# A change to a kernel

A Trainium2 kernel in Tile for eight cores. Each change is traced through the code before it is run; then its result is given, and at the end why.

## The inputs

From the reference program:

~~~python
kernel_name = 'mk_sandwich_d2_jaxref_r8_1e046e'
~~~

The reference program's inputs, by name, type and shape, before any split over the cores:

~~~text
L0_attn_x: bfloat16 [2, 512, 256]
L0_attn_wq: bfloat16 [256, 256]
L0_attn_wk: bfloat16 [64, 256]
L0_attn_wv: bfloat16 [64, 256]
L0_attn_wo: bfloat16 [256, 256]
L0_ffn_W1: bfloat16 [1024, 256]
L0_ffn_W2: bfloat16 [256, 1024]
L0_ffn_W3: bfloat16 [1024, 256]
L1_attn_Wk: bfloat16 [256, 256]
L1_attn_bk: bfloat16 [256]
L1_attn_Wv: bfloat16 [256, 256]
L1_attn_bv: bfloat16 [256]
L1_attn_Wr: bfloat16 [256, 256]
L1_attn_br: bfloat16 [256]
L1_attn_Wo: bfloat16 [256, 256]
L1_attn_bo: bfloat16 [256]
L1_attn_tmk: bfloat16 [256]
L1_attn_tmv: bfloat16 [256]
L1_attn_tmr: bfloat16 [256]
L1_attn_u: bfloat16 [256]
L1_attn_w: bfloat16 [256]
L1_ffn_gate_w: bfloat16 [256, 32]
L1_ffn_wg: bfloat16 [32, 256, 96]
L1_ffn_wu: bfloat16 [32, 256, 96]
L1_ffn_wd: bfloat16 [32, 96, 256]
L1_ffn_sg: bfloat16 [256, 704]
L1_ffn_su: bfloat16 [256, 704]
L1_ffn_sd: bfloat16 [704, 256]
L1_ffn_seg: bfloat16 [256, 1]
~~~

## The kernel

This version passes the check below.

~~~python
import ml_dtypes
import numpy as np
from contextlib import ExitStack
import concourse.bass as bass
import concourse.tile as tile
from concourse import mybir
from concourse.masks import make_identity
F32 = mybir.dt.float32
BF = mybir.dt.bfloat16
I32 = mybir.dt.int32
F16 = mybir.dt.float16
ENG = mybir.EngineType
NF = 3776
ACT = mybir.ActivationFunctionType
ALU = mybir.AluOpType
AX = mybir.AxisListType
GROUPS = [list(range(8))]
EPS = 1e-5
def input_shard_spec():
    all8 = (("core_a", "core_b", "hbm"), None)
    spec = {n: all8 for n in ("L0_ffn_W1", "L0_ffn_W3", "L0_ffn_W2", "L1_attn_Wk", "L1_attn_Wv", "L1_attn_Wr", "L1_attn_Wo")}
    spec["L0_attn_x"] = ("core_a", None, None)
    return spec
def _hadamard(n):
    h = np.ones((1, 1), np.float32)
    while h.shape[0] < n:
        h = np.block([[h, h], [h, -h]])
    return h
def kernel(tc: tile.TileContext, ins: dict, outs: list) -> None:
    nc = tc.nc
    v, a, g, t, sy = nc.vector, nc.scalar, nc.gpsimd, nc.tensor, nc.sync
    out = outs[0]
    es = ExitStack()
    with es:
        es.enter_context(tc.manual_schedule(engines={ENG.PE, ENG.Activation, ENG.DVE, ENG.SP, ENG.Pool}))
        sb = es.enter_context(tc.sbuf_pool(name="sb", bufs=1))
        wk2 = es.enter_context(tc.sbuf_pool(name="wk2", bufs=2))
        ps = es.enter_context(tc.psum_pool(name="ps", bufs=1))
        def S(shape, dt=BF, name=None):
            return sb.tile(shape, dt, name=name)
        def PG(shape, dt=F32):
            return ps.tile(shape, dt, name="pg", tag="g", bufs=4)
        def PS2(shape, dt=F32):
            return ps.tile(shape, dt, name="ps2", tag="s", bufs=2)
        x_sb = S([128, 4, 256], BF, "x_sb")
        xv = ins["L0_attn_x"][0, :, :].rearrange("(n p) d -> p n d", p=128)
        wkv_n = S([128, 256], BF, "wkv_n")
        def load_nat(name, nm, ob, eng=sy):
            tl = S([128, ob, ins[name].shape[1]], BF, nm)
            eng.dma_start(tl[:], ins[name][:, :].rearrange("(o p) i -> p o i", p=128))
            return tl
        sy.dma_start(x_sb[:, 0:2, :], xv[:, 0:2, :])
        sy.dma_start(x_sb[:, 2:4, :], xv[:, 2:4, :])
        wq_n = load_nat("L0_attn_wq", "wq_n", 2)
        sy.dma_start(wkv_n[0:64, :], ins["L0_attn_wk"][:, :])
        sy.dma_start(wkv_n[64:128, :], ins["L0_attn_wv"][:, :])
        w13_n = S([128, 2, 256], BF, "w13_n")
        sy.dma_start(w13_n[:, 0, :], ins["L0_ffn_W1"][:, :])
        sy.dma_start(w13_n[:, 1, :], ins["L0_ffn_W3"][:, :])
        w2_n = S([32, 1024], BF, "w2_n")
        sy.dma_start(w2_n[:], ins["L0_ffn_W2"][:, :])
        wt_n = S([32, 4, 256], BF, "wt_n")
        for i, nm in enumerate(("Wk", "Wv", "Wr", "Wo")):
            sy.dma_start(wt_n[:, i, :], ins["L1_attn_" + nm][:, :])
        had_d = nc.inline_tensor((_hadamard(128) / 32.0).astype(ml_dtypes.bfloat16))
        had = S([128, 128], BF, "had")
        sy.dma_start(had[:], had_d[:, :])
        cols = {}
        def load_col(nm, eng=sy):
            c = S([128, 2], BF, "c_" + nm)
            eng.dma_start(c[:], ins["L1_attn_" + nm][:].rearrange("(k p) -> p k", p=128))
            cols[nm] = c
        for nm in ("tmk", "tmv"):
            load_col(nm)
        wo_n = load_nat("L0_attn_wo", "wo_n", 2)
        bo_r = S([1, 256], BF, "bo_r")
        bz_r = S([3, 256], BF, "bz_r")
        bv_r = S([1, 256], BF, "bv_r")
        gw = S([128, 2, 33], BF, "gw")
        wgs = S([128, 32, 2, 96], BF, "wgs")
        wus = S([128, 32, 2, 96], BF, "wus")
        sgs = S([128, 2, 704], BF, "sgs")
        sus = S([128, 2, 704], BF, "sus")
        wds = S([128, 30, 256], BF, "wds")
        def load_exp(dst, nm, qs=range(4)):
            srcw = ins[nm][:, :, :].rearrange("e (p k) f -> p e (k f)", k=2)
            for q in range(4):
                if q in qs:
                    sy.dma_start(dst[:, 8 * q:8 * q + 8, :, :].rearrange("p e k f -> p e (k f)"), srcw[:, 8 * q:8 * q + 8, :])
        load_exp(wgs, "L1_ffn_wg")
        xr0 = S([128, 256], BF, "xr0")
        js = sy.partition_id() % 4
        for m in range(4):
            sy.dma_start(xr0[32 * m:32 * m + 32, :], ins["L0_attn_x"][0, bass.ds(js * 32 + 128 * m, 32), :])
        def small_loads():
            for nm in ("tmr", "w", "br"):
                load_col(nm, g)
            g.dma_start(bo_r[:], ins["L1_attn_bo"][:].unsqueeze(0))
            for i, nm in enumerate(("u", "bk", "w")):
                g.dma_start(bz_r[i:i + 1, :], ins["L1_attn_" + nm][:].unsqueeze(0))
            g.dma_start(sgn[:], sgn_d[:, :])
            g.dma_start(bv_r[:], ins["L1_attn_bv"][:].unsqueeze(0))
            g.dma_start(gw[:, :, 0:32], ins["L1_ffn_gate_w"][:, :].rearrange("(p k) e -> p k e", k=2))
            g.dma_start(gw[:, :, 32:33], ins["L1_ffn_seg"][:, :].rearrange("(p k) e -> p k e", k=2))
        def late_loads():
            sy.dma_start(sgs[:], ins["L1_ffn_sg"][:, :].rearrange("(p k) f -> p k f", k=2))
            sy.dma_start(sus[:], ins["L1_ffn_su"][:, :].rearrange("(p k) f -> p k f", k=2))
            load_exp(wus, "L1_ffn_wu", range(2))
        def last_loads():
            sdv, wdv = ins["L1_ffn_sd"], ins["L1_ffn_wd"][:, :, :].rearrange("e f d -> (e f) d")
            sy.dma_start(wds[:, 0:5, :], sdv[0:640, :].rearrange("(n p) d -> p n d", p=128))
            sy.dma_start(wds[0:64, 5, :], sdv[640:704, :])
            sy.dma_start(wds[64:128, 5, :], wdv[0:64, :])
            for n0, n1 in ((0, 8), (8, 16), (16, 23)):
                sy.dma_start(wds[:, 6 + n0:6 + n1, :],
                             wdv[64 + 128 * n0:64 + 128 * n1, :].rearrange("(n p) d -> p n d", p=128))
                if n0 == 0:
                    load_exp(wus, "L1_ffn_wu", [3])
            sy.dma_start(wds[0:64, 29, :], wdv[3008:3072, :])
        a.preload_act_table_set("natural_log_exp_and_others")
        ident = S([128, 128], BF, "ident")
        make_identity(nc, ident[:])
        tri = S([128, 128], BF, "tri")
        g.memset(tri[:], 60000.0)
        g.affine_select(out=tri[:], in_=tri[:], compare_op=ALU.is_ge, fill=0.0, base=0,
                        pattern=[[1, 128]], channel_multiplier=-1)
        blk = S([128, 4], F32, "blk")
        g.memset(blk[:], 0.0)
        for r in range(4):
            g.memset(blk[32 * r:32 * r + 32, r:r + 1], 1.0)
        hz = S([128, 32], F32, "hz")
        g.memset(hz[:], 1.0)
        g.memset(hz[:, 0:8:4], 0.0)
        wqT = S([128, 2, 8, 128], BF, "wqT")
        g.memset(wqT[:, :, 4:8, :], 0.0)
        Pb = [[S([128, 8, 128], F16, f"Pa{i}"), S([128, 8, 128], F16, f"Pb{i}"), S([128, 8, 160], F16, f"Pc{i}"), S([128, 8, 128], F16, f"Pd{i}")] for i in range(2)]
        wkT = S([128, 2, 2, 128], BF, "wkT")
        V9 = S([128, 4, 8, 9], F16, "V9")
        onesf = S([128, 128], F32, "onesf")
        ones1 = S([1, 128], BF, "ones1")
        sgn_d = nc.inline_tensor(np.repeat(np.array([[1.0], [1.0], [-1.0]], np.float32), 128, axis=1).astype(ml_dtypes.bfloat16))
        sgn = S([3, 128], BF, "sgn")
        epst = S([128, 1], F32, "epst")
        sums = S([128, 4], F32, "sums")
        hr = S([128, 72], F16, "hr")
        C = S([128, 2, 40], F32, "C")
        D = S([128, 2, 8, 33], F32, "D")
        E1 = S([128, 8, 33], F32, "E1")
        zer = S([128, 512], BF, "zer")
        v.memset(zer[:], 0.0)
        v.memset(epst[:], EPS)
        hl = S([128, 2], F32, "hl")
        v.memset(hl[:], 0.0)
        v.memset(hl[0:64, 0:1], 1.0)
        v.memset(hl[64:128, 1:2], 1.0)
        v.memset(hr[:, 0:8], 0.0)
        v.memset(C[:], 0.0)
        v.memset(D[:, :, :, 0], 0.0)
        v.memset(E1[:, :, 0], 0.0)
        v.memset(wkT[:], 0.0)
        v.memset(wqT[:, :, 0:4, :], 0.0)
        v.memset(onesf[:], 1.0)
        v.memset(ones1[:], 1.0)
        v.memset(V9[:], 1.0)
        pid = v.partition_id()
        j = pid % 4
        b4 = (pid // 4) * 4
        isel = S([128, 160], F16, "isel")
        v.tensor_copy(isel[:, 0:128], ident[:])
        v.tensor_copy(isel[:, 128:160], ident[:, bass.ds(j * 32, 32)])
        id16 = isel[:, 0:128]
        ajunk = S([128, 512], BF, "ajunk")
        for P in Pb:
            g.memset(P[1][:, :, 0:32], 0.0)
            g.memset(P[2][:, :, 0:64], 0.0)
            g.memset(P[3][:, :, 0:96], 0.0)
        def warm(n, cols_=512):
            pw = PG([128, 512], F32)
            for _ in range(n):
                t.matmul(pw[:, 0:cols_], lhsT=zer[:, 0:128], rhs=zer[:, 0:cols_], start=True, stop=True)
        def small(nm):
            return wk2.tile([128, 1], F32, name=nm)
        def rsq(var, eps, tag):
            l = small(tag + "l")
            r = small(tag + "r")
            a.activation(l[:], var, ACT.Ln, bias=eps)
            a.activation(r[:], l[:], ACT.Exp, scale=-0.5)
            return r
        def stats(src, tag):
            st = wk2.tile([128, 6], F32, name=tag + "st")
            mv = wk2.tile([128, 2], F32, name=tag + "mv")
            v.bn_stats(st[:], src)
            v.bn_aggr(mv[:], st[:])
            return mv
        def ln_pair(py, xc, vx1, eps, neps, tag):
            mv = stats(py, tag)
            junk = wk2.tile([128, 256], F32, name="junk")
            c2 = small(tag + "c2")
            v.scalar_tensor_tensor(junk[:], py, 2.0 / 256, xc, ALU.mult, ALU.mult, accum_out=c2[:])
            yc = wk2.tile([128, 256], F32, name="yc")
            v.tensor_scalar(yc[:], py, mv[:, 0:1], None, ALU.subtract)
            l = small(tag + "l")
            r = small(tag + "r")
            rsqr = small(tag + "rr")
            a.activation(l[:], mv[:, 1:2], ACT.Ln, bias=eps)
            a.activation(r[:], l[:], ACT.Exp, scale=-0.5)
            a.activation(rsqr[:], l[:], ACT.Exp, scale=-1.0)
            s1 = small(tag + "s1")
            v.scalar_tensor_tensor(s1[:], c2[:], r[:], vx1, ALU.mult, ALU.add)
            l2 = small(tag + "l2")
            r2 = small(tag + "r2")
            a.activation(l2[:], rsqr[:], ACT.Ln, scale=neps, bias=s1[:])
            a.activation(r2[:], l2[:], ACT.Exp, scale=-0.5)
            xcn = S([128, 256], F32, tag + "xc")
            v.scalar_tensor_tensor(xcn[:], yc[:], r[:], xc, ALU.mult, ALU.add)
            xh = S([128, 256], F16, tag + "xh")
            v.tensor_scalar(xh[:], xcn[:], r2[:], None, ALU.mult)
            v2 = S([128, 1], F32, tag + "v2")
            v.scalar_tensor_tensor(v2[:], rsqr[:], neps, s1[:], ALU.mult, ALU.add)
            v.tensor_scalar(v2[:], v2[:], 1.0, None, ALU.add)
            return xh, xcn, v2
        def to_feature_major(src, dst, step=False, eng=None):
            p = PG([128, 2, 128], F16)
            for k in range(2):
                in_ = src[:, k:256:2] if step else src[:, k * 128:(k + 1) * 128]
                t.transpose(p[:, k, :], in_, id16)
            if eng is v:
                v.tensor_copy(dst, p[:])
            else:
                a.copy(dst, p[:])
        mv4 = S([128, 4, 2], F32, "mv4")
        xh = S([128, 4, 256], F16, "xh")
        xT = S([128, 2, 4, 160], F16, "xT")
        wvT = S([128, 2, 64], BF, "wvT")
        Ksb = S([128, 2, 512], BF, "Ksb")
        Qsb = S([128, 2, 4, 128], BF, "Qsb")
        pt = {}
        def ap_kb(kb):
            v.tensor_scalar(xh[:, kb, :], x_sb[:, kb, :], mv4[:, kb, 0:1], rs4[:, kb:kb + 1], ALU.subtract, ALU.mult)
        def tr_kb(kb):
            if kb < 2:
                ptile.append(PS2([128, 2, 512], F32))
            p = (ptile[kb][:, 0] if kb < 2 else PG([128, 512], F32))[:, 0:320].rearrange("p (k f) -> p k f", k=2)
            for k in range(2):
                t.matmul(p[:, k, :], lhsT=xh[:, kb, k * 128:(k + 1) * 128], rhs=isel[:], start=True, stop=True)
            pt[kb] = p
        def ev(kb, eng):
            (v.tensor_copy if eng is v else a.copy)(xT[:, :, kb, :], pt[kb])
        def k_evac(s, p, b0, b1):
            return v.tensor_scalar(Ksb[:, s, 128 * b0:128 * b1], p[:, 0:128 * (b1 - b0)], kb1[:], None, ALU.add)
        def k_proj(s, b0, b1):
            p = PG([128, 512], F32)
            for k in range(2):
                k_mm(s, p, k, b0, b1)
            return p
        def k_mm(s, p, k, b0, b1):
            n = 128 * (b1 - b0)
            return t.matmul(p[:, 0:n].rearrange("p (b c) -> p b c", c=128), lhsT=wkT[:, k, s, :], rhs=xT[:, k, b0:b1, 0:128],
                            start=(k == 0), stop=(k == 1))
        def q_proj(s, eng):
            p = PG([128, 4, 128], F32)
            for gg in range(4):
                for k in range(2):
                    t.matmul(p[:, gg, :].rearrange("p (m r) -> p m r", r=32), lhsT=wqT[:, k, 4 * s + gg, :],
                             rhs=xT[:, k, :, 128:160], start=(k == 0), stop=(k == 1))
            (a.copy if eng is a else eng.tensor_copy)(Qsb[:, s, :, :], p[:])
        kb1 = S([128, 1], F32, "kb1")
        v.tensor_reduce(kb1[:], ident[:, 8:128:32], axis=AX.X, op=ALU.add)
        mask = S([128, 32], F16, "mask")
        v.tensor_copy(mask[:], tri[:, bass.ds(j * 32, 32)])
        pw = PG([128, 6, 128], BF)
        ptile = []
        def w_tr(i, src):
            for k in range(2):
                t.transpose(pw[:, 2 * i + k, :], src[:, k * 128:(k + 1) * 128], ident[:])
        def wq_sign(s):
            for k in range(2):
                a.activation(wqT[:, k, 4 * s:4 * s + 4, :].rearrange("p g (r w) -> p r g w", w=32)[:, :, :, 0:8],
                             pw[:, 2 * s + k, :].rearrange("p (r g d) -> p r g d", g=4, d=8), ACT.Sign)
        def bn(kb):
            st = wk2.tile([128, 6], F32, name="st4", bufs=4)
            v.bn_stats(st[:], x_sb[:, kb, :])
            return st
        lr = S([128, 4], F32, "lr")
        rs4 = S([128, 4], F32, "rs4")
        def rsq2(k0):
            a.activation(lr[:, k0:k0 + 2], mv4[:, k0:k0 + 2, 1], ACT.Ln, bias=epst[:])
            a.activation(rs4[:, k0:k0 + 2], lr[:, k0:k0 + 2], ACT.Exp, scale=-0.5)
        warm(7)
        wqf = wq_n[:].rearrange("p o i -> p (o i)")
        for k0 in (0, 2):
            sts = [bn(k0), bn(k0 + 1)]
            for i in range(2):
                v.bn_aggr(mv4[:, k0 + i, :], sts[i][:])
        rsq2(0)
        a.activation(ajunk[:], wqf, ACT.Abs, accum_out=sums[:, 0:1])
        rsq2(2)
        w_tr(0, wq_n[:, 0])
        w_tr(1, wq_n[:, 1])
        w_tr(2, wkv_n)
        a.activation(ajunk[:, 0:256], wkv_n[:], ACT.Abs, accum_out=sums[:, 3:4])
        for kb in range(4):
            ap_kb(kb)
            tr_kb(kb)
            if kb == 0:
                a.activation(wkT[:].rearrange("p k s (r w) -> p k (s r) w", w=32)[:, :, :, 0:8],
                             pw[:, 4:6, 0:64].rearrange("p k (h d) -> p k h d", d=8), ACT.Sign)
                wq_sign(0)
                ev(0, a)
            if kb == 2:
                ev(2, a)
        v.tensor_scalar(sums[:, 1:3], hl[:], sums[:, 3:4], None, ALU.mult)
        ev(1, v)
        ev(3, v)
        psm = ptile[0][:, 1, 0:4]
        t.matmul(psm[:, 0:3], lhsT=onesf[:], rhs=sums[:, 0:3], start=True, stop=True)
        p13 = ptile[1][:, 1, 0:256].bitcast(BF).rearrange("p (w k f) -> p w k f", w=2, k=2)
        for w in range(2):
            for k in range(2):
                t.transpose(p13[:, w, k, :], w13_n[:, w, k * 128:(k + 1) * 128], ident[:])
        scl = S([128, 4], F32, "scl")
        v.tensor_scalar(scl[:, 1:3], psm[:, 1:3], 1.0 / 16384, EPS, ALU.mult, ALU.max)
        v.tensor_scalar(scl[:, 0:1], psm[:, 0:1], 1.0 / 65536, EPS, ALU.mult, ALU.max)
        esc = S([128, 1], F32, "esc")
        v.scalar_tensor_tensor(esc[:], scl[:, 0:1], float(1.0 / np.sqrt(8.0)), scl[:, 1:2], ALU.mult, ALU.mult)
        wq_sign(1)
        a.activation(wvT[:], pw[:, 4:6, 64:128], ACT.Sign)
        k_evac(0, k_proj(0, 0, 1), 0, 1)
        q_proj(0, a)
        snd = S([128, 1152], BF, "snd")
        rcv = S([128, 8, 1152], BF, "rcv")
        s13 = snd[:, 0:512].rearrange("p (w k f) -> p w k f", w=2, k=2)
        s2 = snd[:, 512:768].bitcast(F16)
        s4 = snd[:, 768:1152].rearrange("p (i k f) -> p i k f", i=6, k=2)
        v.tensor_copy(s13, p13)
        k_evac(0, k_proj(0, 1, 4), 1, 4)
        tms = S([128, 4, 2], F32, "tms")
        for i, nm in enumerate(("tmk", "tmv")):
            g.tensor_copy(tms[:, 2 * i, :], cols[nm][:])
            g.tensor_scalar(tms[:, 2 * i + 1, :], cols[nm][:], -1.0, 1.0, ALU.mult, ALU.add)
        q_proj(1, a)
        def v_proj():
            p = PG([128, 4, 64], F32)
            for kb in range(4):
                for k in range(2):
                    t.matmul(p[:, kb, :], lhsT=xT[:, k, kb, 0:128], rhs=wvT[:, k, :], start=(k == 0), stop=(k == 1))
            v.tensor_copy(V9[:, :, :, 0:8], p[:].rearrange("p n (h d) -> p n h d", d=8))
        fill = []
        xc0 = S([128, 256], F32, "xc0")
        mv0 = S([128, 2], F32, "mv0")
        epsa = S([128, 1], F32, "epsa")
        nepsa = S([128, 1], F32, "nepsa")
        vxe0 = S([128, 1], F32, "vxe0")
        st_x = S([128, 6], F32, "st_x")
        def f_res2():
            v.bn_aggr(mv0[:], st_x[:])
            v.tensor_scalar(xc0[:], xr0[:], mv0[:, 0:1], None, ALU.subtract)
            v.tensor_scalar(vxe0[:], mv0[:, 1:2], 1.0 + EPS, None, ALU.add)
        def f_voA():
            v.tensor_reduce(sums[:, 3:4], wo_n[:].rearrange("p o i -> p (o i)"), axis=AX.X, op=ALU.add,
                            apply_absolute_value=True)
        def f_vo():
            p = PG([128, 1], F32)
            t.matmul(p[:], lhsT=onesf[:], rhs=sums[:, 3:4], start=True, stop=True)
            vo = S([128, 2], F32, "vo")
            yield lambda: None
            yield lambda: v.tensor_scalar(scl[:, 3:4], p[:], 1.0 / 65536, EPS, ALU.mult, ALU.max)
            yield lambda: v.tensor_tensor(vo[:, 0:1], scl[:, 2:3], scl[:, 3:4], ALU.mult)
            yield lambda: v.reciprocal(vo[:, 1:2], vo[:, 0:1])
            yield lambda: v.tensor_scalar(epsa[:], vo[:, 1:2], vo[:, 1:2], EPS, ALU.mult, ALU.mult)
            yield lambda: v.tensor_scalar(nepsa[:], vo[:, 1:2], vo[:, 1:2], -EPS, ALU.mult, ALU.mult)
        vo_ops = f_vo()
        def f_vo1():
            for op in vo_ops:
                op()
                break
        w2f = [S([128, 8, 32], F32 if i < 3 else F16, f"w2f{i}") for i in range(4)]
        def f_w2():
            p = PG([128, 8, 32], BF)
            for hi in range(8):
                t.transpose(p[:, hi, :], w2_n[:, hi * 128:(hi + 1) * 128], ident[0:32, 0:32])
            v.tensor_copy(w2f[0][:], p[:])
            for i, d in enumerate((4, 2, 1)):
                cv = w2f[i][:].rearrange("p (x two d) f -> p x two d f", two=2, d=d)
                nv = w2f[i + 1][:].rearrange("p (x two d) f -> p x two d f", two=2, d=d)
                if d == 4:
                    A_, B_, C_, D_ = cv[:, 0, 0], cv[:, 0, 1], nv[:, 0, 0], nv[:, 0, 1]
                else:
                    A_, B_, C_, D_ = cv[:, :, 0], cv[:, :, 1], nv[:, :, 0], nv[:, :, 1]
                g.tensor_tensor(C_, A_, B_, ALU.add)
                g.tensor_tensor(D_, A_, B_, ALU.subtract)
        def f_w2h():
            p = PG([128, 256], F32)
            t.matmul(p[:], lhsT=had[:], rhs=w2f[3][:].rearrange("p a b -> p (a b)"), start=True, stop=True)
            v.tensor_copy(s2, p[:])
        def f_wt():
            p = PG([128, 4, 2, 32], BF)
            for w in range(4):
                for k in range(2):
                    t.transpose(p[:, w, k, :], wt_n[:, w, k * 128:(k + 1) * 128], ident[0:32, 0:32])
            for w in range(2):
                v.tensor_tensor(s4[:, 2 * w:2 * w + 2], p[:, w].unsqueeze(1).to_broadcast([128, 2, 2, 32]),
                                tms[:, 2 * w:2 * w + 2, :].unsqueeze(3).to_broadcast([128, 2, 2, 32]), ALU.mult)
            v.tensor_copy(s4[:, 4:6], p[:, 2:4])
        w2c = S([128, 2], F32, "w2c")
        brf = S([128, 2], F32, "brf")
        tmr = S([128, 2], F32, "tmr")
        def consts():
            g.tensor_scalar(w2c[:], cols["w"][:], 2.0, None, ALU.mult)
            g.tensor_copy(brf[:], cols["br"][:])
            g.tensor_copy(tmr[:], cols["tmr"][:])
        def f_send():
            with tc.collective(replica_groups=GROUPS, shared_outs=[rcv[:]], sems=1) as cc:
                (rs,) = cc.sems
                inc = cc.remote_dma_broadcast_einops(rcv[:], snd[:], remote_sem=rs, repeat="R p f -> S p R f")
                cc.wait_inc(rs, inc, acquire=[rcv[:]])
            sy.dma_start(gate[:], rcv[0:1, 7, 1150:1152])
            late_loads()
            small_loads()
            consts()
        gate = S([1, 2], BF, "gate")
        def W13(w, k, hb):
            return rcv[:, hb, (2 * w + k) * 128:(2 * w + k + 1) * 128]
        def W2P(hi):
            return rcv[:, :, 512 + 32 * hi:512 + 32 * hi + 32].bitcast(F16)
        wts = S([128, 10, 256], BF, "wts")
        def f_wts():
            g.tensor_copy(wts[:].rearrange("p i (r f) -> p r i f", r=8),
                          rcv[:, :, 768:1088].rearrange("p r (i f) -> p r i f", f=32))
        def WTl(i, k, h):
            return wts[:, 2 * i + k, h * 128:(h + 1) * 128]
        def WTr(i, k):
            o = 768 + (2 * i + k) * 32
            return rcv[:, :, o:o + 32]
        po = {}
        groups = [(s, rp) for s in range(2) for rp in range(2)]
        items = [(gi, it) for gi in range(4) for it in ((0, 1, 2), (0, 2, 1))[gi % 2]]
        sc_t = {}
        parts = [[(0, 0, 128)], [(1, 32, 96)], [(2, 64, 64), (3, 96, 32)]]
        def score_ops(n, pss):
            gi, it = items[n]
            s, rp = groups[gi]
            o = 0
            w = sum(x_[2] for x_ in parts[it])
            for kb, q0, nq in parts[it]:
                for r2 in range(2):
                    r = 2 * rp + r2
                    yield lambda r2=r2, r=r, o=o, kb=kb, nq=nq, q0=q0: t.matmul(
                        pss[:, r2, 0:4 * w].rearrange("p (g q) -> p g q", g=4)[:, :, o:o + nq],
                        lhsT=Ksb[32 * r:32 * r + 9, s, kb * 128:(kb + 1) * 128],
                        rhs=Qsb[32 * r:32 * r + 9, s, :, q0:128],
                        start=True, stop=True, tile_position=(32 * r, 0))
                o += nq
        def scores(n):
            sc_t[n] = PS2([128, 2, 512], F32)
            for op in score_ops(n, sc_t[n]):
                op()
        def exp_op(n, pss, b=None):
            gi, it = items[n]
            w = (128, 96, 96)[it]
            P = Pb[gi % 2 if b is None else b][it]
            o = (0, 32, 64)[it]
            return a.activation(P[:, :, o:o + w].rearrange("p (r g) q -> p r g q", r=2),
                                pss[:, :, 0:4 * w].rearrange("p r (g q) -> p r g q", g=4), ACT.Exp, scale=esc[:])
        def mask_ops(n, b=None):
            gi, it = items[n]
            b = gi % 2 if b is None else b
            P = Pb[b][it]
            o = (0, 32, 64)[it]
            pairs = [(P[:, :, o:o + 32], P[:, :, o:o + 32])]
            if it == 2:
                pairs.append((Pb[b][3][:, :, 96:128], P[:, :, 128:160]))
            for d, src in pairs:
                yield lambda d=d, src=src: v.tensor_tensor(d, src, mask[:].unsqueeze(1).to_broadcast([128, 8, 32]), ALU.min)
        def av_ops(n, pov, b=None):
            gi, it = items[n]
            s, rp = groups[gi]
            b = gi % 2 if b is None else b
            P = Pb[b][it]
            for h in range(8):
                r, gg = 2 * rp + h // 4, h % 4
                if it < 2:
                    mats = [(P[:, h, :], it)]
                else:
                    mats = [(P[:, h, 0:128], 2), (Pb[b][3][:, h, :], 3)]
                for lh, kb in mats:
                    yield lambda lh=lh, kb=kb, r=r, gg=gg, h=h: t.matmul(
                        pov[:, r, gg, :], lhsT=lh, rhs=V9[:, kb, 4 * s + r, :], start=(n % 6 == 0 and h == 0),
                        stop=(n % 6 == 5 and h == 7))
        def av(n):
            s = groups[items[n][0]][0]
            if n % 6 == 0:
                po[s] = ps.tile([128, 4, 4, 9], F32, name="po", tag="g", bufs=4)
            for op in av_ops(n, po[s]):
                op()
        at = S([128, 2, 16, 8], F16, "at")
        atT = S([128, 2, 128], F16, "atT")
        pat = {}
        rec = S([128, 2, 16], F32, "rec")
        def norm_ops(s, pov):
            pv_ = pov.rearrange("p r g e -> p (r g) e")
            yield lambda: v.reciprocal(rec[:, s], pv_[:, :, 8])
            yield lambda: v.tensor_tensor(at[:, s], pv_[:, :, 0:8], rec[:, s].unsqueeze(2).to_broadcast([128, 16, 8]), ALU.mult)
        def norm(s):
            for op in norm_ops(s, po[s][:]):
                op()
        def at_t(s):
            return t.transpose(pat[0][:, s, :], at[:, s].rearrange("p h d -> p (h d)"), id16)
        def norm_t(s):
            if s == 0:
                pat[0] = PG([128, 2, 128], F16)
            at_t(s)
        mxb = S([128, 4], BF, "mxb")
        pqk = S([128, 2], F32, "pqk")
        m1 = S([1, 1], F32, "m1")
        fi = S([1, 1], F32, "fi")
        pbd = {}
        def f_mx(i):
            src = Ksb[:, i % 2, :] if i < 2 else Qsb[:, i % 2, :, :].rearrange("p g q -> p (g q)")
            v.tensor_reduce(mxb[:, i:i + 1], src, axis=AX.X, op=ALU.max, apply_absolute_value=True)
        def f_pqk():
            v.tensor_tensor(pqk[:], mxb[:, 0:2], mxb[:, 2:4], ALU.mult)
        def f_bound1():
            pbd[0] = PG([1, 2, 4], F32)
            for s in range(2):
                t.matmul(pbd[0][:, s, :], lhsT=pqk[:, s:s + 1], rhs=blk[:], start=True, stop=True)
        def f_bound2():
            v.tensor_reduce(m1[:], pbd[0][:].rearrange("p s r -> p (s r)"), axis=AX.X, op=ALU.max)
            v.tensor_scalar(fi[:], m1[:], esc[0:1, :], None, ALU.mult)
        LIMIT = int(np.float32(10.0).view(np.int32))
        Mk = S([128, 512], F32, "Mk")
        mx = S([128, 2, 4, 4], F32, "mx")
        Lm = S([128, 128], BF, "Lm")
        def sequence(name, flag, body, tiles):
            chain = tc.alloc_semaphore("chain_" + name)
            n_ = [0]
            def seq(eng, ins_fn):
                eng.wait_ge(chain, n_[0])
                ins_fn().then_inc(chain, 1)
                n_[0] += 1
            with tc.If(flag > LIMIT):
                done = {}
                with tc.tile_critical(name=name, done=done):
                    body(seq)
                    done[(chain, n_[0])] = tiles
        def row_max():
            pslow = PG([128, 512], F32)
            def body(seq):
                for kb in range(4):
                    seq(v, lambda: v.memset(Lm[:], 0.0))
                    if kb:
                        seq(v, lambda: v.memset(Lm[:, 0:32 * kb], -1e30))
                    seq(v, lambda: v.tensor_scalar(Lm[:, 32 * kb:32 * kb + 32], mask[:], 0.5, -1e30, ALU.is_lt, ALU.mult))
                    seq(t, lambda: t.matmul(pslow[:, 0:128], lhsT=Lm[:], rhs=ident[:], start=True, stop=True))
                    seq(v, lambda: v.tensor_copy(Mk[:, kb * 128:(kb + 1) * 128], pslow[:, 0:128]))
                for s in range(2):
                    for r in range(4):
                        for gg in range(4):
                            seq(t, lambda: t.matmul(pslow[:], lhsT=Qsb[32 * r:32 * r + 9, s, gg, :],
                                                    rhs=Ksb[32 * r:32 * r + 9, s, :], start=True, stop=True,
                                                    tile_position=(32 * r, 0)))
                            seq(v, lambda: v.tensor_tensor(pslow[:], pslow[:], Mk[:], ALU.add))
                            seq(v, lambda: v.tensor_reduce(mx[:, s, r, gg:gg + 1], pslow[:], axis=AX.X, op=ALU.max))
                for s in range(2):
                    for gg in range(4):
                        seq(v, lambda: v.memset(Lm[:], 0.0))
                        seq(v, lambda: v.tensor_scalar(Lm[:, 8:128:32], mx[:, s, :, gg], -1.0, None, ALU.mult))
                        seq(t, lambda: t.matmul(pslow[:, 0:128], lhsT=Lm[:], rhs=ident[:], start=True, stop=True))
                        seq(v, lambda: v.tensor_tensor(Qsb[:, s, gg, :], Qsb[:, s, gg, :], pslow[:, 0:128], ALU.add))
                for op in score_ops(6, sc_t[6]):
                    seq(t, op)
            flag = nc.values_load(fi[0:1, 0:1].bitcast(I32), engines=[ENG.PE, ENG.DVE])
            sequence("rowmax", flag, body, [Qsb, Ksb, mx, Mk, Lm, pslow, ident, mask, sc_t[6]])
        redo_flag = []
        def f_flag():
            redo_flag.append(nc.values_load(fi[0:1, 0:1].bitcast(I32), engines=[ENG.PE, ENG.DVE, ENG.Activation]))
        def redo():
            pslow = PG([128, 4, 4, 9], F32)
            pss = PS2([128, 2, 512], F32)
            def body(half):
                def run(seq):
                    for n in range(3 * half, 3 * half + 3):
                        for op in score_ops(n, pss):
                            seq(t, op)
                        seq(a, lambda: exp_op(n, pss, 0))
                        for op in mask_ops(n, 0):
                            seq(v, op)
                        for op in av_ops(n, pslow, 0):
                            seq(t, op)
                    if half:
                        for op in norm_ops(0, pslow[:]):
                            seq(v, op)
                        seq(t, lambda: at_t(0))
                return run
            for half in range(2):
                sequence(f"redo{half}", redo_flag[0], body(half),
                         [Qsb, Ksb, pslow, pss, mask, V9, esc] + Pb[0] + ([at, pat[0], rec, isel] if half else []))
        woT = S([128, 2, 256], BF, "woT")
        pwo = {}
        def f_wo():
            pwo[0] = PG([128, 2, 256], BF)
            for k in range(2):
                for s in range(2):
                    t.transpose(pwo[0][:, k, s * 128:(s + 1) * 128], wo_n[:, s, k * 128:(k + 1) * 128], ident[:])
        fillers = {0: [v_proj, f_w2, lambda: f_mx(1)], 1: [lambda: f_mx(3), f_pqk],
                   5: [f_w2h, f_wt], 6: [f_send, f_wts, f_voA], 7: [lambda: norm(0)],
                   8: [f_wo, lambda: norm_t(0)], 9: [f_flag], 10: [f_vo1]}
        scores(0)
        scores(1)
        f_mx(0)
        f_mx(2)
        k_evac(1, k_proj(1, 0, 4), 0, 4)
        for n in range(12):
            exp_op(n, sc_t[n])
            if n == 11:
                av(10)
                a.activation(woT[:], pwo[0][:], ACT.Sign)
                redo()
            if n in (3, 4):
                scores(n + 2)
            if n == 3:
                f_bound1()
                f_bound2()
            if n == 4:
                row_max()
            for op in mask_ops(n):
                op()
            if n + 2 < 12 and n not in (3, 4):
                scores(n + 2)
            if 0 < n < 11:
                av(n - 1)
            for f in fillers.get(n, []):
                f()
        av(11)
        warm(1)
        for _ in range(3):
            f_vo1()
        norm(1)
        norm_t(1)
        v.bn_stats(st_x[:], xr0[:])
        v.tensor_copy(atT[:], pat[0][:])
        f_vo1()
        f_vo1()
        f_res2()
        warm(1)
        py = PG([128, 256], F32)
        for k in range(2):
            t.matmul(py[:], lhsT=atT[:, k, :], rhs=woT[:, k, :], start=(k == 0), stop=(k == 1))
        warm(6)
        xh1, xc1, v1_ = ln_pair(py[:], xc0[:], vxe0[:], epsa[:], nepsa[:], "n1")
        a.preload_act_table(ACT.Silu)
        xT1 = S([128, 2, 128], F16, "xT1")
        to_feature_major(xh1[:], xT1[:], eng=v)
        hT = S([128, 8, 128], BF, "hT")
        for q in range(4):
            p = PG([128, 2, 2, 128], F32)
            for wi in range(2):
                for b in range(2):
                    for k in range(2):
                        t.matmul(p[:, wi, b, :], lhsT=W13(wi, k, 2 * q + b), rhs=xT1[:, k, :], start=(k == 0), stop=(k == 1))
            sl = wk2.tile([128, 2, 128], F32, name="sl", bufs=4)
            a.activation(sl[:], p[:, 0], ACT.Silu)
            v.tensor_tensor(hT[:, 2 * q:2 * q + 2, :], sl[:], p[:, 1], ALU.mult)
        a.preload_act_table_set("natural_log_exp_and_others")
        py = PG([128, 256], F32)
        for hb in range(8):
            t.matmul(py[:], lhsT=hT[:, hb, :], rhs=W2P(hb), start=(hb == 0), stop=(hb == 7))
        pk = PG([128, 2, 128], F32)
        pv = PG([128, 2, 128], F32)
        for pp, br_, rh in ((pk, bz_r, sgn[:]), (pv, bv_r, ones1[:])):
            for h in range(2):
                t.matmul(pp[:, h, :], lhsT=br_[:, h * 128:(h + 1) * 128], rhs=rh, start=(h == 0), stop=False)
        warm(7)
        hmask = S([128, 8], F32, "hmask")
        v.tensor_copy(hmask[:], hz[:, bass.ds(j * 8, 8)])
        xh2, xc2, v2_ = ln_pair(py[:], xc1[:], v1_[:], epst[:], -EPS, "n2")
        XP = S([128, 2, 4, 33], F16, "XP")
        p = PG([128, 2, 128], F16)
        for k in range(2):
            t.transpose(p[:, k, :], xh2[:, k * 128:(k + 1) * 128], id16)
        hs = S([128, 2, 4], F16, "hs")
        v.tensor_copy(hs[:], p[:].rearrange("p k (m r) -> p k m r", r=32)[:, :, :, 31])
        v.tensor_copy(XP[:, :, :, 1:33], p[:].rearrange("p k (m r) -> p k m r", r=32))
        with tc.collective(replica_groups=GROUPS, shared_outs=[hr[:, 8:72]], sems=1) as cc:
            (rs,) = cc.sems
            inc = cc.remote_dma_broadcast_einops(hr[:, 8:72].rearrange("p (s f) -> p s f", s=8),
                                                 hs[:].rearrange("p k m -> p (k m)"), remote_sem=rs,
                                                 repeat="R p f -> S p R f")
            cc.wait_inc(rs, inc, acquire=[hr[:, 8:72]])
        slot = b4 + (j + 3) % 4
        hbase = slot * 8 + (j + 3) // 4 + 7
        hx = S([128, 2, 4], F16, "hx")
        v.tensor_tensor(hx[:], hr[:, bass.ds(hbase, 8)].rearrange("p (k m) -> p k m", k=2),
                        hmask[:].rearrange("p (k m) -> p k m", k=2), ALU.mult)
        v.tensor_copy(XP[:, :, :, 0], hx[:])
        def kv_main(pp, wp, h):
            o_ = pp[:, h, :].rearrange("p (m r) -> p m r", r=32)
            for k in range(2):
                t.matmul(o_, lhsT=WTl(wp, k, h), rhs=XP[:, k, :, 1:33], start=False, stop=False)
            for k in range(2):
                t.matmul(o_[:, :, 1:32], lhsT=WTl(wp + 1, k, h), rhs=XP[:, k, :, 1:32], start=False, stop=False)
        def kv_halo(pp, wp):
            for h in range(2):
                o_ = pp[:, h, :].rearrange("p (m r) -> p m r", r=32)
                for k in range(2):
                    t.matmul(o_[:, :, 0], lhsT=WTl(wp + 1, k, h), rhs=hx[:, k, :], start=False, stop=(k == 1 and h == 1))
        kv_main(pk, 0, 0)
        kv_main(pk, 0, 1)
        kv_main(pv, 2, 0)
        kv_halo(pk, 0)
        kv_main(pv, 2, 1)
        kv_halo(pv, 2)
        gate3 = S([1, 2], F16, "gate3")
        sy.dma_start(gate3[:], hr[0:1, 70:72])
        load_exp(wus, "L1_ffn_wu", [2])
        dm = S([128, 2, 128], F32, "dm")
        ym = S([128, 2, 128], F32, "ym")
        ysum = S([128, 8], F32, "ysum")
        cs = S([128, 3, 8], F32, "cs")
        yms = ym[:].rearrange("p h (m r) -> p (h m) r", r=32)
        E1f = E1[:].rearrange("p n r -> p (n r)")
        def seg(ap):
            return ap.rearrange("p h (m r) -> p (h m) r", r=32)
        v.tensor_scalar(dm[:], pk[:], 0.0, None, ALU.min)
        a.activation(D[:, 1, :, 1:33], seg(dm[:]), ACT.Exp)
        for h in range(2):
            v.tensor_scalar(ym[:, h, :], pk[:, h, :], 0.0, w2c[:, h:h + 1], ALU.max, ALU.add)
        a.activation(E1[:, :, 1:33], yms, ACT.Exp, scale=-1.0)
        v.tensor_tensor(D[:, 0, :, 1:33], seg(pv[:]), D[:, 1, :, 1:33], ALU.mult)
        v.tensor_reduce(ysum[:], yms, axis=AX.X, op=ALU.add)
        dx = S([128, 2, 4, 32], F32, "dx")
        rin = S([128, 2, 4, 32], BF, "rin")
        g.tensor_tensor(dx[:], XP[:, :, :, 1:33], XP[:, :, :, 0:32], ALU.subtract)
        for k in range(2):
            a.activation(dx[:, k], dx[:, k], ACT.Copy, scale=tmr[:, k:k + 1])
        g.tensor_tensor(rin[:], dx[:], XP[:, :, :, 0:32], ALU.add)
        a.activation(cs[:, 2, :], ysum[:], ACT.Exp, scale=-1.0)
        g.tensor_tensor(cs[:, 2, :], cs[:, 2, :], hmask[:], ALU.mult)
        A = S([128, 2, 264], F32, "A")
        for q in (1, 0):
            v.tensor_tensor_scan(A[:, q, :], E1f, D[:, q].rearrange("p n r -> p (n r)"), 0.0, ALU.mult, ALU.add)
        v.tensor_copy(cs[:, 0:2, :], A[:].rearrange("p q (n r) -> p q n r", r=33)[:, :, :, 32])
        cr = S([128, 8, 24], F32, "cr")
        with tc.collective(replica_groups=GROUPS, shared_outs=[cr[:]], sems=1) as cc:
            (rs,) = cc.sems
            inc = cc.remote_dma_broadcast_einops(cr[:], cs[:].rearrange("p q n -> p (q n)"), remote_sem=rs,
                                                 repeat="R p f -> S p R f")
            rf = rin[:].rearrange("p k m r -> p k (m r)")
            sg = S([128, 2, 128], F32, "sg")
            sgb = S([128, 2, 128], BF, "sgb")
            a.activation(sg[:], rf, ACT.Exp, scale=-1.0)
            a.activation(sg[:], sg[:], ACT.Ln, bias=onesf[:, 0:1])
            a.activation(sgb[:], sg[:], ACT.Exp, scale=-1.0)
            rsl = S([128, 2, 128], BF, "rsl")
            g.tensor_tensor(rsl[:], sgb[:], rf, ALU.mult)
            pr = PG([128, 2, 128], F32)
            for h in range(2):
                for k in range(2):
                    t.matmul(pr[:, h, :], lhsT=WTl(4, k, h), rhs=rsl[:, k, :], start=(k == 0), stop=(k == 1))
            rr = S([128, 2, 128], F32, "rr")
            for h in range(2):
                a.activation(rr[:, h, :], pr[:, h, :], ACT.Identity, bias=brf[:, h:h + 1])
            cc.wait_inc(rs, inc, acquire=[cr[:]])
        py = PG([128, 256], F32)
        t.matmul(py[:], lhsT=ones1[:], rhs=bo_r[:], start=True, stop=False)
        warm(5)
        gate2 = S([1, 2], F32, "gate2")
        sy.dma_start(gate2[:], cr[0:1, 7, 22:24])
        last_loads()
        ct = S([128, 3, 8, 4], F32, "ct")
        v.tensor_copy(ct[:], cr[:, bass.ds(b4, 4), :].rearrange("p j (q n) -> p q n j", q=3))
        for q in (1, 0):
            v.tensor_tensor_scan(C[:, q, 1:33], ct[:, 2].rearrange("p n j -> p (n j)"),
                                 ct[:, q].rearrange("p n j -> p (n j)"), 0.0, ALU.mult, ALU.add)
        v.tensor_tensor(D[:, :, :, 0], C[:, :, bass.ds(j, 32)].rearrange("p q (n f) -> p q n f", f=4)[:, :, :, 0],
                        hmask[:].unsqueeze(1).to_broadcast([128, 2, 8]), ALU.mult)
        A2 = S([128, 2, 264], F32, "A2")
        A2v = A2[:].rearrange("p q (n r) -> p q n r", r=33)[:, :, :, 1:33]
        rb = S([128, 8, 32], F32, "rb")
        ar = S([128, 8, 32], F32, "ar")
        wr = S([128, 2, 128], BF, "wr")
        v.tensor_tensor_scan(A2[:, 1, :], E1f, D[:, 1].rearrange("p n r -> p (n r)"), 0.0, ALU.mult, ALU.add)
        a.activation(rb[:], A2v[:, 1], ACT.Ln)
        a.activation(rb[:], rb[:], ACT.Exp, scale=-1.0)
        D0f = D[:, 0].rearrange("p n r -> p (n r)")
        for h in range(2):
            v.tensor_tensor_scan(A2[:, 0, 132 * h:132 * h + 132], E1f[:, 132 * h:132 * h + 132], D0f[:, 132 * h:132 * h + 132],
                                 0.0, ALU.mult, ALU.add)
        for h in range(2):
            v.tensor_tensor(ar[:, 4 * h:4 * h + 4], A2v[:, 0, 4 * h:4 * h + 4], rr[:, h, :].rearrange("p (m r) -> p m r", r=32), ALU.mult)
        for h in range(2):
            v.tensor_tensor(wr[:, h, :].rearrange("p (m r) -> p m r", r=32), ar[:, 4 * h:4 * h + 4], rb[:, 4 * h:4 * h + 4], ALU.mult)
        for h in range(2):
            t.matmul(py[:], lhsT=wr[:, h, :], rhs=WTr(5, h), start=False, stop=(h == 1))
        warm(6)
        xh3, xc3, v3_ = ln_pair(py[:], xc2[:], v2_[:], epst[:], -EPS, "n3")
        a.preload_act_table(ACT.Silu)
        xT3 = S([128, 2, 128], F16, "xT3")
        to_feature_major(xh3[:], xT3[:], step=True, eng=v)
        x3 = S([128, 256], F32, "x3")
        g.tensor_scalar(x3[:], xc3[:], mv0[:, 0:1], None, ALU.add)
        pg_ = PG([128, 33], F32)
        for k in range(2):
            t.matmul(pg_[:], lhsT=xT3[:, k, :], rhs=gw[:, k, :], start=(k == 0), stop=(k == 1))
        chunks = [("s", 0, 352), ("s", 352, 352)] + [("e", e, 96 * min(5, 32 - e)) for e in range(0, 32, 5)]
        offs = [0]
        for c_ in chunks:
            offs.append(offs[-1] + c_[2])
        pgus = {}
        def gate_up(ci):
            kind, o, w = chunks[ci]
            if ci == 2:
                pgu = (PG([128, 512], F32), PG([128, 512], F32))
            else:
                pt_ = PS2([128, 2, 512], F32)
                pgu = (pt_[:, 0], pt_[:, 1])
            for wi, (we, ws) in enumerate(((wgs, sgs), (wus, sus))):
                for k in range(2):
                    rhs = ws[:, k, o:o + w] if kind == "s" else we[:, o:o + w // 96, k, :]
                    t.matmul(pgu[wi][:, 0:w], lhsT=xT3[:, k, :], rhs=rhs, start=(k == 0), stop=(k == 1))
            pgus[ci] = pgu
        h_all = S([128, NF], BF, "h_all")
        s1s = {}
        def silu(ci):
            w = chunks[ci][2]
            s1 = wk2.tile([128, 480], F32, name="s1", bufs=3)
            a.activation(s1[:, 0:w], pgus[ci][0][:, 0:w], ACT.Silu)
            s1s[ci] = s1
        def muls(ci):
            kind, o, w = chunks[ci]
            pu, s1 = pgus[ci][1], s1s[ci]
            if kind == "s":
                v.scalar_tensor_tensor(h_all[:, offs[ci]:offs[ci] + w], pu[:, 0:w], sig[:], s1[:, 0:w], ALU.mult, ALU.mult)
            else:
                for i in range(w // 96):
                    v.scalar_tensor_tensor(h_all[:, offs[ci] + 96 * i:offs[ci] + 96 * i + 96], pu[:, 96 * i:96 * i + 96],
                                           cw[:, o + i:o + i + 1], s1[:, 96 * i:96 * i + 96], ALU.mult, ALU.mult)
        tgroups = [(b, min(4, 30 - b)) for b in range(0, 30, 4)]
        hTs = {}
        def trans(ti, dve=False):
            b0, nb = tgroups[ti]
            p = PG([128, 4, 128], BF)
            hTm = wk2.tile([128, 4, 128], BF, name="hTm", bufs=3)
            for i in range(nb):
                m = min(128, NF - (b0 + i) * 128)
                t.transpose(p[0:m, i, :], h_all[:, (b0 + i) * 128:(b0 + i) * 128 + m], ident[:])
            full = nb if (b0 + nb) * 128 <= NF else nb - 1
            cp = v.tensor_copy if dve else a.copy
            cp(hTm[:, 0:full], p[:, 0:full])
            if full < nb:
                cp(hTm[0:64, full], p[0:64, full])
            hTs[ti] = hTm
        pacc = PG([128, 256], F32)
        def down(ti):
            b0, nb = tgroups[ti]
            for i in range(nb):
                m = min(128, NF - (b0 + i) * 128)
                t.matmul(pacc[:], lhsT=hTs[ti][0:m, i, :], rhs=wds[0:m, b0 + i, :], start=(ti == 0 and i == 0),
                         stop=(ti == len(tgroups) - 1 and i == nb - 1))
        gate_up(0)
        lg = S([128, 33], F32, "lg")
        v.tensor_copy(lg[:], pg_[:])
        m8 = S([128, 8], F32, "m8")
        v.max(m8[:], lg[:, 0:32])
        nm = S([128, 1], F32, "nm")
        v.tensor_scalar(nm[:], m8[:, 0:1], -0.5, None, ALU.mult)
        th = S([128, 33], F32, "th")
        a.activation(th[:, 32:33], lg[:, 32:33], ACT.Tanh, scale=0.5)
        a.activation(th[:, 0:32], lg[:, 0:32], ACT.Tanh, scale=0.5, bias=nm[:])
        sig = S([128, 1], F32, "sig")
        v.tensor_scalar(sig[:], th[:, 32:33], 0.5, 0.5, ALU.mult, ALU.add)
        gate_up(1)
        gate_up(2)
        silu(0)
        silu(1)
        silu(2)
        us = S([128, 352], F32, "us")
        a.activation(us[:], pgus[1][1][:, 0:352], ACT.Copy, scale=sig[:])
        g.tensor_tensor(h_all[:, 352:704], us[:], s1s[1][:, 0:352], ALU.mult)
        cd = S([128, 32], F32, "cd")
        v.tensor_scalar(cd[:], th[:, 0:32], -1.0, 1.0, ALU.mult, ALU.add)
        v.reciprocal(cd[:], cd[:])
        muls(0)
        ce = S([128, 32], F32, "ce")
        v.scalar_tensor_tensor(ce[:], th[:, 0:32], 1.0, cd[:], ALU.add, ALU.mult)
        cm = S([128, 32], F32, "cm")
        csum = S([128, 1], F32, "csum")
        v.scalar_tensor_tensor(cm[:], lg[:, 0:32], m8[:, 3:4], ce[:], ALU.is_ge, ALU.mult, accum_out=csum[:])
        v.reciprocal(csum[:], csum[:])
        cw = S([128, 32], F32, "cw")
        v.tensor_scalar(cw[:], cm[:], csum[:], None, ALU.mult)
        nt = 0
        nd = 0
        nch = len(chunks)
        for ci in range(2, nch):
            if ci + 1 < nch:
                gate_up(ci + 1)
                silu(ci + 1)
            muls(ci)
            nt0 = nt
            while nt < len(tgroups) and (tgroups[nt][0] + tgroups[nt][1]) * 128 <= offs[ci]:
                trans(nt)
                nt += 1
            while nd < nt0:
                down(nd)
                nd += 1
        while nt < len(tgroups):
            if nd < nt - 1:
                down(nd)
                nd += 1
            trans(nt, nt == len(tgroups) - 1)
            nt += 1
        a.preload_act_table_set("natural_log_exp_and_others")
        while nd < nt:
            down(nd)
            nd += 1
        mv = stats(pacc[:], "n4")
        r = rsq(mv[:, 1:2], epst[:], "n4a")
        yc = wk2.tile([128, 256], F32, name="yc")
        v.tensor_scalar(yc[:], pacc[:], mv[:, 0:1], None, ALU.subtract)
        xo = S([128, 256], BF, "xo")
        v.scalar_tensor_tensor(xo[:], yc[:], r[:], x3[:], ALU.mult, ALU.add)
        og = S([128, 8, 256], BF, "og")
        with tc.collective(replica_groups=GROUPS, shared_outs=[og[:]], sems=2) as cc:
            incs = [cc.remote_dma_broadcast_einops(og[64 * q:64 * q + 64], xo[64 * q:64 * q + 64, :], remote_sem=cc.sems[q],
                                                   repeat="R p f -> S p R f") for q in range(2)]
            for q in range(2):
                cc.wait_inc(cc.sems[q], incs[q], acquire=[og[64 * q:64 * q + 64]])
                for m in (2 * q, 2 * q + 1):
                    for bb in range(2):
                        eng = (sy, a, g, sy, a, g, sy, g)[2 * m + bb]
                        eng.dma_start(out[bb, 128 * m:128 * m + 128, :].rearrange("(jj r) d -> r jj d", r=32),
                                      og[32 * m:32 * m + 32, 4 * bb:4 * bb + 4, :])
~~~

## The check

Each version is built for the chip and then run in the instruction-level simulator with its race detector on. The run must end, and the outputs must be finite and agree with the reference within bounds. A version can fail by a data race, a semaphore race, a deadlock, NaN or inf, wrong values, a read of memory that it has not written, or a refusal by the build. The simulator fills memory that was never written with NaN and refuses most reads of bytes that still belong to an earlier tile. Tile gives a tile its slot at its first write; tiles of one tag take their slots in the order in which the code first writes them, while other ready work may be reordered; a deadlock over slots is found when the kernel is built.

## Change 1, to the kernel above

~~~diff
--- before.py
+++ after.py
@@ -323,6 +323,9 @@
         v.tensor_scalar(scl[:, 0:1], psm[:, 0:1], 1.0 / 65536, EPS, ALU.mult, ALU.max)
         esc = S([128, 1], F32, "esc")
         v.scalar_tensor_tensor(esc[:], scl[:, 0:1], float(1.0 / np.sqrt(8.0)), scl[:, 1:2], ALU.mult, ALU.mult)
+        ecap = S([128, 1], F32, "ecap")
+        v.tensor_scalar(ecap[:], esc[:], 0.01, None, ALU.min)
+        eflag = S([1, 1], F32, "eflag")
         wq_sign(1)
         a.activation(wvT[:], pw[:, 4:6, 64:128], ACT.Sign)
         k_evac(0, k_proj(0, 0, 1), 0, 1)
@@ -461,7 +464,7 @@
             P = Pb[gi % 2 if b is None else b][it]
             o = (0, 32, 64)[it]
             return a.activation(P[:, :, o:o + w].rearrange("p (r g) q -> p r g q", r=2),
-                                pss[:, :, 0:4 * w].rearrange("p r (g q) -> p r g q", g=4), ACT.Exp, scale=esc[:])
+                                pss[:, :, 0:4 * w].rearrange("p r (g q) -> p r g q", g=4), ACT.Exp, scale=(ecap if n < 6 and b is None else esc)[:])
         def mask_ops(n, b=None):
             gi, it = items[n]
             b = gi % 2 if b is None else b
@@ -521,12 +524,13 @@
         def f_pqk():
             v.tensor_tensor(pqk[:], mxb[:, 0:2], mxb[:, 2:4], ALU.mult)
         def f_bound1():
+            v.tensor_scalar(eflag[:], esc[0:1, :], 0.01, 1e30, ALU.is_gt, ALU.mult)
             pbd[0] = PG([1, 2, 4], F32)
             for s in range(2):
                 t.matmul(pbd[0][:, s, :], lhsT=pqk[:, s:s + 1], rhs=blk[:], start=True, stop=True)
         def f_bound2():
             v.tensor_reduce(m1[:], pbd[0][:].rearrange("p s r -> p (s r)"), axis=AX.X, op=ALU.max)
-            v.tensor_scalar(fi[:], m1[:], esc[0:1, :], None, ALU.mult)
+            v.tensor_scalar(fi[:], m1[:], esc[0:1, :], eflag[:], ALU.mult, ALU.max)
         LIMIT = int(np.float32(10.0).view(np.int32))
         Mk = S([128, 512], F32, "Mk")
         mx = S([128, 2, 4, 4], F32, "mx")
~~~

### Trace

1. The diff, in order.
   - Hunk 1 adds `ecap` [128,1] F32 = min(`esc`, 0.01) on VectorE, and names `eflag` [1,1] F32.
   - Hunk 2 makes `exp_op` take `ecap` as scale when `n < 6 and b is None`, else `esc`.
   - Hunk 3 writes `eflag` in `f_bound1` as (`esc` > 0.01)·1e30, and turns `fi` from `m1*esc` into max(`m1*esc`, `eflag`).
   - No PSUM bank, pool tag, explicit semaphore or loop bound changes.

2. Who writes `ecap` before its first read? `v.tensor_scalar(ecap[:], esc[:], 0.01, None, ALU.min)` follows the `scalar_tensor_tensor` that writes all 128 partitions of `esc`. The first reader is `exp_op(0, sc_t[0])`, issued much later on ScalarE. Both are plain tile accesses outside a critical section, so the VectorE read-after-write on `esc` and the cross-engine read of `ecap` each get a dependency. The Trainium skill warns that VectorE program order alone does not make a just-written [P,1] scalar visible; here the tracked dependency supplies the wait. All bytes read are written.

3. Who writes `eflag` before `f_bound2` reads it? At n = 3 the loop calls `f_bound1()` and then `f_bound2()`. The first writes `eflag[:]` from `esc[0:1, :]`; the second reads it as the second scalar. One element on partition 0 is written and the same element is read. Closed.

4. Are the new operands legal? `is_gt` then `mult` with immediates 0.01 and 1e30 yields 0 or 1e30, finite in F32. The `fi` instruction has two pointer scalars, `esc[0:1, :]` and `eflag[:]`; the Trainium skill requires both to share a dtype, and both are F32. Input `m1`, both scalars and output all start at partition 0 in SBUF, so no quadrant differs. `ecap[:]` is a [128,1] F32 scale pointer with the same form as `esc[:]`. Two one-column tiles need no space sum.

5. What does the condition select? Python parses `(ecap if (n < 6 and b is None) else esc)`.
   - n = 0: main loop, b None, `ecap`.
   - n = 5: `ecap`.
   - n = 6 and n = 11: `esc`.
   - In `redo`, `exp_op(n, pss, 0)` has b = 0, so `esc` for n = 0..5.

   The `sequence` list for `redo` names `esc`, which is still the only scale read inside the critical block. `ecap` need not be listed.

6. Case `esc` ≤ 0.01: `ecap` equals `esc` bit for bit, `eflag` is 0, and `fi` = max(m1·esc, 0). `m1` is a maximum of sums of products of absolute maxima, so it is non-negative and `fi` is unchanged. Every value equals the earlier one.

7. Case `esc` > 0.01: items 0..5 are exponentiated with the wrong scale. Does something always replace them? `eflag` = 1e30, so `fi` ≥ 1e30. Its I32 pattern is positive and above the pattern of 10.0, hence `flag > LIMIT` holds in `row_max` and in both `redo` halves. `values_load` in `row_max` (n = 4) and in `f_flag` (n = 9) come after `fi` is written at n = 3. The redo halves cover n = 0,1,2 and 3,4,5, which are exactly the capped items. Half 1 ends with `norm_ops(0, ...)` and `at_t(0)`, rewriting `at[:, 0]` and `pat[0][:, 0, :]`. `atT` is copied after the loop, so it takes the redone data.

8. Is items 6..11's use of the uncapped `esc` consistent in that case? `row_max` at n = 4 shifts `Qsb` and reissues `score_ops(6, sc_t[6])`; items 7..11 are scored afterwards. They see shifted scores, and `esc` is the true scale. Both comparisons use the same 0.01, so no `esc` is capped without being flagged.

9. Does a capped pass leave anything dangerous behind? The cap only lowers the positive exponents, so F16 overflow becomes less likely than before. Division is by the column of ones in `V9`, and the denominators are sums of exponentials as earlier.

10. Chain counts: `sequence` counts one increment per call, and no call is added. The extra VectorE instruction at n = 3 waits only on `esc`, finished long before, so the manual order gains no cycle.

11. Weighing: no fault was met. The riskiest new access is the `ecap` read for items 0..5, closed by `eflag` entering `fi` through `ALU.max`, which forces the redo with `esc`. The remaining doubt is the rare path itself, if the drawn weights are large enough to enter it. The forecast is that the version passes.

Verdict before the run: it passes the check (chance of passing: 93 in 100).

### Result

The version passed the check.

## Why change 1 passed

A near version produced NaN or inf:

~~~text
concourse.bass_interp.WorkerFailure: Worker process crashed during simulation: 1 (exit code 1), 2 (exit code 1), 3 (exit code 1), 4 (exit code 1), 5 (exit code 1), 6 (exit code 1), 7 (exit code 1), 8 (exit code 1)
Worker 1 raised bass_rust.NonfiniteError: dt.float32@ps2_364_set:[[1024, 128], [1, 1024]]_acted has 52887 nonfinite elements, 40.349578857421875%
(The other workers' errors are in this exception's `raised`, and on stderr.)
~~~

From that version to this one:

~~~diff
--- before.py
+++ after.py
@@ -323,5 +323,8 @@
         v.tensor_scalar(scl[:, 0:1], psm[:, 0:1], 1.0 / 65536, EPS, ALU.mult, ALU.max)
         esc = S([128, 1], F32, "esc")
-        v.scalar_tensor_tensor(esc[:], scl[:, 0:1], float(6000.0 / np.sqrt(8.0)), scl[:, 1:2], ALU.mult, ALU.mult)
+        v.scalar_tensor_tensor(esc[:], scl[:, 0:1], float(1.0 / np.sqrt(8.0)), scl[:, 1:2], ALU.mult, ALU.mult)
+        ecap = S([128, 1], F32, "ecap")
+        v.tensor_scalar(ecap[:], esc[:], 0.01, None, ALU.min)
+        eflag = S([1, 1], F32, "eflag")
         wq_sign(1)
         a.activation(wvT[:], pw[:, 4:6, 64:128], ACT.Sign)
@@ -462,5 +465,5 @@
             o = (0, 32, 64)[it]
             return a.activation(P[:, :, o:o + w].rearrange("p (r g) q -> p r g q", r=2),
-                                pss[:, :, 0:4 * w].rearrange("p r (g q) -> p r g q", g=4), ACT.Exp, scale=esc[:])
+                                pss[:, :, 0:4 * w].rearrange("p r (g q) -> p r g q", g=4), ACT.Exp, scale=(ecap if n < 6 and b is None else esc)[:])
         def mask_ops(n, b=None):
             gi, it = items[n]
@@ -522,4 +525,5 @@
             v.tensor_tensor(pqk[:], mxb[:, 0:2], mxb[:, 2:4], ALU.mult)
         def f_bound1():
+            v.tensor_scalar(eflag[:], esc[0:1, :], 0.01, 1e30, ALU.is_gt, ALU.mult)
             pbd[0] = PG([1, 2, 4], F32)
             for s in range(2):
@@ -527,5 +531,5 @@
         def f_bound2():
             v.tensor_reduce(m1[:], pbd[0][:].rearrange("p s r -> p (s r)"), axis=AX.X, op=ALU.max)
-            v.tensor_scalar(fi[:], m1[:], esc[0:1, :], None, ALU.mult)
+            v.tensor_scalar(fi[:], m1[:], esc[0:1, :], eflag[:], ALU.mult, ALU.max)
         LIMIT = int(np.float32(10.0).view(np.int32))
         Mk = S([128, 512], F32, "Mk")
~~~

The riskiest place is the scale of the unshifted items 0..5. They may be exponentiated with `ecap` instead of `esc`, which is sound only if the redo follows whenever the two differ. `ALU.max` with `eflag[:]` forces that: `esc` > 0.01 gives `fi` of at least 1e30, above `LIMIT`, and both redo halves rerun n = 0..5 with b = 0, hence `esc`. At or below 0.01, `ecap` equals `esc` and `eflag` is 0. The rule comes from the code.

The near version had `float(6000.0 / np.sqrt(8.0))` and `scale=esc[:]` in every item. Its message names a `ps2` tile after activation, 52887 of 131072 elements. The 1024 columns fit a full width-128 item; unshifted item 0 or 3 is likely, because about 40% nonfinite fits positive scores overflowing. A later redo could not help, since the checker stops at this nonfinite activation result.

This version has the factor 1.0, as the starting kernel does, and that alone restores finite exponentials. The run does not isolate the cap: 6000 with the cap is not run. The cap bounds the scale, not the product with the score, so it guarantees no finite F16. Likely `esc` here is below 0.01 and the edit changes no value, but its value is not printed.

On a chip. No chip run of this version is shown, and a pass in the simulator leaves that open.

The trace in hindsight. The forecast was right. Step 7 decided it, with steps 5, 6 and 8: which items are capped, that the flag forces both redo halves, and that the values are unchanged otherwise. Step 9 is false in "The cap only lowers the positive exponents": a scale lowered to 0.01 also moves negative exponents towards zero. Its claim that overflow becomes less likely stands. Its "Division is by the column of ones in `V9`" is also wrong as worded: that column makes the sums in column 8 of the accumulator, and `norm_ops` multiplies by the reciprocal of those sums. The counts of steps 5, 7 and 10 recompute correctly: n = 0..5 capped, halves 0..2 and 3..5, no chain call added. The pass settles that build and operands are accepted. It does not settle the doubt of step 11 about the rare path, because the run does not print whether `esc` exceeded 0.01.

To carry over. When a guarded first pass is given a different scale, check that the guard's flag is raised in every case where the scales differ, and that the redo covers all of those items with the true scale. Check also that the first pass stays finite, since a later redo does not undo a nonfinite intermediate in the checker.
